# A change to a kernel

A Trainium2 kernel in raw Bass. Each change is traced through the code before it is run; then its result is given, and at the end why.

## The inputs

From the reference program:

~~~python
kernel_name = 'mk_cond_seq_d1_seqx_r2_a1fec1'
~~~

The reference program's inputs, by name, type and shape:

~~~text
x: float32 [32, 128, 512]
cond_1024: float32 [32, 512]
mask_BxSxSx11_ik0: int32 [32, 128, 128, 11]
L0_cond_W_self: float32 [512, 1024]
L0_cond_b_self: float32 [512]
L0_cond_w_bias: float32 [11]
L0_cond_b_bias: float32 []
L0_cond_Wq: float32 [2, 512, 512]
L0_cond_bq: float32 [2, 512]
L0_cond_Wk: float32 [2, 512, 512]
L0_cond_bk: float32 [2, 512]
L0_cond_Wout: float32 [2, 16, 32, 512]
L0_cond_bout: float32 [2, 512]
~~~

## The kernel

This version passes the check below. Parts that the changes do not touch are left out, as marked.

~~~python
from contextlib import ExitStack
import numpy as np
import concourse.bass as bass
from concourse import mybir
F32 = mybir.dt.float32
F32R = mybir.dt.float32r
I32 = mybir.dt.int32
ALU = mybir.AluOpType
ACT = mybir.ActivationFunctionType
AX_X = mybir.AxisListType.X
P = 128
NEG = -9000000000000000.0
def cond_gat_kernel(nc, xkT, xrT, xT, condT, member, adj, WvT, WqqT, b_self, w_bias, b_bias, WqT, bq, WkT, bk,
                    WoT, bout, v_dram, out):
    B, _, FC, N = xT.shape
    F = FC * P
    G, _, _, GB, R = xrT.shape
    L = w_bias.shape[1]
    M = N - R
    MP, DH, D = 32, 32, 2
    HP = F // (2 * DH)
    NB = N // 32
    TOK, REST, KT = GB * N, GB * R, B * M
    KH = KT // 2
    KB = KT // P
    SCALE = float(1.0 / np.sqrt(DH))
    assert HP == 2 * FC and KT % P == 0 and 4 * MP == P and KH <= 512
    with ExitStack() as ctx:
        def sb(name, shape, dt=F32, where=ctx):
            return where.enter_context(nc.sbuf_tensor(name, shape, dt))
        def sem(name):
            return ctx.enter_context(nc.semaphore(name))
# ... lines 33 to 40 left out
        bself_c, bq_c, bk_c = sb("bself_c", [P, FC]), sb("bq_c", [P, HP]), sb("bk_c", [P, HP])
# ... lines 42 to 58 left out
        sf_hi, sf_lo = sb("sf_hi", [P, FC, GB, N], F32R), sb("sf_lo", [P, FC, GB, N], F32R)
        sf = [sb(f"sf{k}", [P, FC, GB, N]) for k in range(2)]
# ... lines 61 to 72 left out
        SLOTS = 10
# ... lines 74 to 76 left out
        psum = ctx.enter_context(nc.psum_tensor("psum", [P, 8, 512], F32))
        bank = [psum[:, k, :] for k in range(8)]
# ... lines 79 to 92 left out
        xk_rounded, xk_split = sem("xk_rounded"), sem("xk_split")
        xk_paired, xk_summed, kv_sums_done, kv_onehot = sem("xk_paired"), sem("xk_summed"), sem("kv_sums_done"), sem("kv_onehot")
        cond_done, cond_rounded, cond_split = sem("cond_done"), sem("cond_rounded"), sem("cond_split")
        bk_scaled = sem("bk_scaled")
        kv_mm, kv_kept, kv_rounded, kv_split = sem("kv_mm"), sem("kv_kept"), sem("kv_rounded"), sem("kv_split")
        key_mm, key_kept = sem("key_mm"), sem("key_kept")
        val_mm, val_kept = sem("val_mm"), sem("val_kept")
        x_rounded, x_split, x_paired, x_summed = sem("x_rounded"), sem("x_split"), sem("x_paired"), sem("x_summed")
        sums_done, onehot_done = sem("sums_done"), sem("onehot_done")
        sf_mm, sf_kept, sf_rounded, sf_split, kv_filled = sem("sf_mm"), sem("sf_kept"), sem("sf_rounded"), sem("sf_split"), sem("kv_filled")
        q_mm, q_kept = sem("q_mm"), sem("q_kept")
        adj_step, comb_done = sem("adj_step"), sem("comb_done")
        aff_done, s_done, s_added, s_maxed, s_shifted, s_exped = (sem("aff_done"), sem("s_done"), sem("s_added"),
                                                                  sem("s_maxed"), sem("s_shifted"), sem("s_exped"))
        s_summed, s_inverted, w_done, wt_done = sem("s_summed"), sem("s_inverted"), sem("w_done"), sem("wt_done")
        pv_done, sf_added, result_done = sem("pv_done"), sem("sf_added"), sem("result_done")
        SMALLS = 6
        NKV, NKEY, NVAL = 2 * FC, 2 * HP, D * KB
        WV, WQQ, WK, WO, WQ = 0, 4, 8, 16, 24
        LOADS = 32
        def split_index(load):
            return load if load < WQQ else load - FC
        def key_unit(i):
            pair, k = divmod(i, 4)
            return 2 * pair + k % 2, k // 2
        def early_bank(u):
            return u % 6
        def early_freed(u):
            if u < NKV:
                return kv_rounded, u + 1
            if u < NKV + NKEY:
                return key_kept, u - NKV + 1
            return val_kept, u - NKV - NKEY + 1
        MAIN = [("sum", 0, 0)]
        for g in range(G):
            ahead = 2 if g > 0 else 5
            MAIN += [("self", g, o) for o in range(FC)] + [("query", g, o) for o in range(ahead)]
            MAIN += [("sum", g + 1, 0)] * (g + 1 < G) + [("query", g, o) for o in range(ahead, HP * (1 + (g == G - 1)))]
        def query_span(g, o):
            if g < G - 1:
                return o, slice(0, TOK)
            half, hp = divmod(o, HP)
            return hp, slice(half * TOK // 2, (half + 1) * TOK // 2)
        def main_bank(u):
            return bank[MAIN.index(u) % 3]
        def main_freed(u):
            kind, g, o = u
            if kind == "sum":
                return onehot_done, g + 1
            if kind == "self":
                return sf_rounded, g * FC + o + 1
            return q_kept, g * HP + o + 1
        block = ctx.enter_context(nc.Block())
        @block.sync
        def _(sp):
            def load_weight(i):
                slot = i % SLOTS
                if i >= SLOTS:
                    old = i - SLOTS
                    if WQQ <= old < WK:
                        sp.wait_ge(cond_done, 1)
                    else:
                        sp.wait_ge(w_split, split_index(old) + 1)
                if i < WQQ:
                    src = WvT[i * P:(i + 1) * P, :]
# ... lines 158 to 169 left out
            def load_raw(g, h):
                if g > 0:
                    sp.wait_ge(x_split, (g - 1) * 2 + h + 1)
                    sp.wait_ge(x_paired, (g - 1) * 2 + h + 1)
                sp.dma_start(x_raw[:, h].rearrange("p c (b r) -> p c b r", b=2),
                             xrT[g, :, :, 2 * h:2 * h + 2, :]).then_inc(raw_full[h], 16)
            def load_adj(g, k):
                if g * 2 + k > 0:
                    sp.wait_ge(adj_step, (g * 2 + k - 1) * 5 + 3)
                sp.dma_start(adj_sb[:].rearrange("p a l -> p (a l)"), adj[g, k]).then_inc(adj_full, 16)
            def spread_comb(g, k):
                sp.wait_ge(comb_done, g * 2 + k + 1)
                if g > 1:
                    sp.wait_ge(s_added, (g - 1) * GB)
                for b2 in range(2):
                    for e in range(2):
                        sp.dma_start(comb[g % 2][e * 2 * MP:(e + 1) * 2 * MP, 2 * k + b2, :],
                                     comb_c[k][b2 * 2 * MP:(b2 + 1) * 2 * MP, :]).then_inc(comb_full[g % 2], 16)
            def v_slot(e, d, odd):
                row = (2 * (e ^ odd) + d) * MP
                return v_bd[row:row + MP].rearrange("p b (h q) f -> p (b h) q f", q=2)[:, :, odd, e * DH:(e + 1) * DH]
            def load_values(g):
                if g > 0:
                    sp.wait_ge(pv_done, g * GB)
                for d in range(D):
                    for e in range(2):
                        for odd in range(2):
                            sp.dma_start(v_slot(e, d, odd)[0:M],
                                         v_dram[d, e, odd].rearrange("(m b) c -> m b c", b=B)
                                         [:, g * GB:(g + 1) * GB, :].rearrange("m b (h f) -> m (b h) f", f=DH)
                                         ).then_inc(v_full, 16)
            def load_res(g, b):
                i = g * GB + b
                if i >= 2:
                    sp.wait_ge(stored[b % 2], i // 2 * 16)
                sp.dma_start(x_res[:, b % 2], xT[i]).then_inc(xres_full[b % 2], 16)
            def store(g, b):
                i = g * GB + b
                sp.wait_ge(result_done, i + 1)
                sp.dma_start(out[i], x_res[:, b % 2]).then_inc(stored[b % 2], 16)
# ... lines 210 to 216 left out
            sp.dma_start(ind[:], member).then_inc(small_full, 16)
            sp.dma_start(bself_c[:], b_self).then_inc(small_full, 16)
            sp.dma_start(bq_c[:], bq).then_inc(small_full, 16)
            sp.dma_start(bk_c[:], bk).then_inc(small_full, 16)
# ... lines 221 to 235 left out
            load_raw(1, 1)
            load_adj(1, 0)
            for i in range(NVAL):
                d, r = divmod(i, KB)
                sp.wait_ge(val_kept, i + 1)
                sp.dma_start(v_dram[d, :, :, r * P:(r + 1) * P, :].rearrange("e q p c -> p (e q) c"),
                             v_out[i % 2].rearrange("p (k c) -> p k c", k=4)).then_inc(v_out_free[i % 2], 16)
            load_res(0, 0)
            load_res(0, 1)
            spread_comb(1, 0)
            load_adj(1, 1)
            sp.wait_ge(v_zeroed, 1)
            for d in range(D):
                for e in range(2):
                    for odd in range(2):
                        sp.dma_start(v_slot(e, d, odd)[M:M + 1], bout[d, e, odd:odd + 1]).then_inc(bout_full, 16)
            for k in range(2):
                sp.wait_ge(v_out_free[k], 16 * (NVAL // 2))
            load_values(0)
            load_raw(2, 0)
            load_raw(2, 1)
            spread_comb(1, 1)
            for g in range(G):
                n = g + 1
                if g > 0:
                    store(g - 1, 3)
                    load_res(g, 0)
                    load_res(g, 1)
                if n + 1 < G:
                    load_adj(n + 1, 0)
                store(g, 0)
# ... lines 267 to 284 left out
        def _(pe):
            def three_pass(ps, a_hi, a_lo, b_hi, b_lo, ready=None, close=True):
                for c in range(FC):
                    if ready is not None:
                        ready(c)
                    nc.tensor.matmul(ps, a_hi(c), b_hi(c), start=(c == 0), stop=False)
                    nc.tensor.matmul(ps, a_hi(c), b_lo(c), start=False, stop=False)
                    mm = nc.tensor.matmul(ps, a_lo(c), b_hi(c), start=False, stop=(close and c == FC - 1))
                return mm
            def early(u):
                if u >= 6:
                    pe.wait_ge(*early_freed(u - 6))
                return bank[early_bank(u)]
            def kv_main(h, o, ready=None):
                cols, toks = slice(o * P, (o + 1) * P), slice(h * KH, (h + 1) * KH)
                three_pass(early(h * FC + o)[:, 0:KH], lambda c: wv_hi[:, c, cols], lambda c: wv_lo[:, c, cols],
                           lambda c: xk_hi[:, c, toks], lambda c: xk_lo[:, c, toks], ready, close=False)
            def kv_cond(h, o):
                if o == 0:
                    pe.wait_ge(cond_split, 1)
                    pe.wait_ge(kv_onehot, h + 1)
                nc.tensor.matmul(bank[early_bank(h * FC + o)][:, 0:KH], cvec[:, o * P:(o + 1) * P],
                                 onehot[:, h * KH:(h + 1) * KH], start=False, stop=True).then_inc(kv_mm, 1)
            def kv_sums(h):
                pe.wait_ge(xk_summed, h + 1)
                if h == 0:
                    pe.wait_ge(ones_ready, 1)
                    pe.wait_ge(bank_zeroed, 1)
                else:
                    pe.wait_ge(kv_onehot, 1)
                nc.tensor.matmul(bank[6][:, 0:KH], ones[:], x_pair[:, 0:KH], start=True, stop=True
                                 ).then_inc(kv_sums_done, 1)
            def split_of(load):
                return lambda c: pe.wait_ge(w_split, split_index(load) + c + 1)
            def first_ready(c):
                pe.wait_ge(xk_split, c + 1)
                pe.wait_ge(w_split, split_index(WV) + c + 1)
# ... lines 322 to 326 left out
            for c in range(FC):
                pe.wait_ge(stage_full[WQQ + c], 16)
                mm = nc.tensor.matmul(bank[7], cond_sb[:, c, :], stage[WQQ + c][:], start=(c == 0), stop=(c == FC - 1))
            mm.then_inc(cond_done, 1)
            kv_main(0, 3)
            for o in range(FC):
                kv_cond(0, o)
            pe.wait_ge(xk_split, FC + 1)
            kv_main(1, 0)
            kv_main(1, 1)
# ... lines 337 to 343 left out
            for i in range(NKEY):
                hp, h = key_unit(i)
                cols, toks = slice(hp * P, (hp + 1) * P), slice(h * KH, (h + 1) * KH)
                if i in (0, 2):
                    pe.wait_ge(kv_split, (h + 1) * FC)
                three_pass(early(NKV + i)[:, 0:KH], lambda c: wk_hi[:, c, cols], lambda c: wk_lo[:, c, cols],
                           lambda c: kv_hi[:, c, toks], lambda c: kv_lo[:, c, toks],
                           split_of(WK + hp // FC * FC) if h == 0 and hp % FC == 0 else None).then_inc(key_mm, 1)
            for i in range(NVAL):
                d, r = divmod(i, KB)
                toks = slice(r * P, (r + 1) * P)
                three_pass(early(NKV + NKEY + i), lambda c: kv_hi[:, c, toks], lambda c: kv_lo[:, c, toks],
                           lambda c: wo_hi[d][:, c, :], lambda c: wo_lo[d][:, c, :],
                           split_of(WO + d * FC) if r == 0 else None).then_inc(val_mm, 1)
            def fresh(u):
                i = MAIN.index(u)
                if i >= 3:
                    pe.wait_ge(*main_freed(MAIN[i - 3]))
                else:
                    last = max(v for v in range(NKV + NKEY + NVAL) if early_bank(v) == i)
                    pe.wait_ge(*early_freed(last))
                return main_bank(u)
            def sums(g):
                ps = fresh(("sum", g, 0))
                pe.wait_ge(x_summed, (g + 1) * 2)
                nc.tensor.matmul(ps[:, 0:REST], ones[:], x_sum[:], start=True, stop=True).then_inc(sums_done, 1)
            def self_features(g, o):
                ps = fresh(("self", g, o))[:, 0:REST]
                cols = slice(o * P, (o + 1) * P)
                if o == 0:
                    pe.wait_ge(x_split, (g + 1) * 2)
                three_pass(ps, lambda c: wv_hi[:, c, cols], lambda c: wv_lo[:, c, cols],
                           lambda c: x_hi[:, c, :], lambda c: x_lo[:, c, :], close=False)
                if o == 0:
                    pe.wait_ge(onehot_done, g + 1)
                nc.tensor.matmul(ps, cvec[:, cols], onehot[:, 0:REST], start=False, stop=True).then_inc(sf_mm, 1)
            def queries(g, o):
                hp, toks = query_span(g, o)
                ps = fresh(("query", g, o))[:, 0:toks.stop - toks.start]
                cols = slice(hp * P, (hp + 1) * P)
                if o == 0:
                    pe.wait_ge(sf_split, (g + 1) * FC)
                three_pass(ps, lambda c: wq_hi[:, c, cols], lambda c: wq_lo[:, c, cols],
                           lambda c: sf_hi[:, c].rearrange("p b n -> p (b n)")[:, toks],
                           lambda c: sf_lo[:, c].rearrange("p b n -> p (b n)")[:, toks],
                           split_of(WQ + o // FC * FC) if g == 0 and o % FC == 0 else None).then_inc(q_mm, 1)
            def scores(g, b):
                i = g * GB + b
                if b == 0:
                    pe.wait_ge(q_kept, (g + 1) * HP)
                elif g == G - 1 and b == GB // 2:
                    pe.wait_ge(q_kept, (g + 2) * HP)
                if i >= 2:
                    pe.wait_ge(s_done, i - 1)
                else:
                    pe.wait_ge(val_kept, NVAL)
                for hp in range(HP):
                    cols = slice(hp // 2 * N, (hp // 2 + 1) * N)
                    for j in range(4):
                        to = (j ^ (hp % 2 * 2)) * MP
                        mm = nc.tensor.matmul(aff[b % 2][to:to + M, hp % 2, cols], kT[j * MP:(j + 1) * MP, hp, i * M:(i + 1) * M],
                                              qT[j * MP:(j + 1) * MP, hp, b * N:(b + 1) * N], start=True, stop=True)
                mm.then_inc(aff_done, 1)
            def attend(g, b):
                i = g * GB + b
                pe.wait_ge(wt_done, i + 1)
                if b == 0:
                    pe.wait_ge(v_full, (g + 1) * 16 * 8)
                    if g == 0:
                        pe.wait_ge(bout_full, 16 * 8)
                if i > 0:
                    pe.wait_ge(sf_added, i)
                for hp in range(HP):
                    rows = slice(hp % 2 * 2 * DH, (hp % 2 + 1) * 2 * DH)
                    mm = nc.tensor.matmul(out_ps[rows, hp // 2 * N:(hp // 2 + 1) * N], v_bd[:, b, hp, :],
                                          wT[i % 2][:, hp % 2 * (HP // 2) + hp // 2, :], start=True, stop=True)
                mm.then_inc(pv_done, 1)
            sums(0)
            for o in range(FC):
                self_features(0, o)
            for o in range(5):
                queries(0, o)
            sums(1)
            for o in range(5, HP):
                queries(0, o)
            for g in range(G - 1):
                n = g + 1
                scores(g, 0)
                self_features(n, 0)
                self_features(n, 1)
                scores(g, 1)
                self_features(n, 2)
                self_features(n, 3)
# ... lines 437 to 460 left out
            queries(n, HP + 1)
            scores(n, 1)
            attend(g, 2)
            queries(n, HP + 2)
            queries(n, HP + 3)
            attend(g, 3)
            for o in range(HP + 4, 2 * HP):
                queries(n, o)
            scores(n, 2)
            attend(n, 0)
            scores(n, 3)
            attend(n, 1)
            attend(n, 2)
            attend(n, 3)
        @block.scalar
        def _(act):
            def round_weight(i):
                act.wait_ge(stage_full[i % SLOTS], (i // SLOTS + 1) * 16)
                nc.scalar.activation(weight_hi(i), stage[i % SLOTS][:], ACT.Copy).then_inc(w_rounded, 1)
            def weight_hi(i):
# ... lines 481 to 489 left out
            def kv_out(u):
                h, o = divmod(u, FC)
                toks = slice(h * KH, (h + 1) * KH)
                act.wait_ge(kv_mm, u + 1)
                ps = bank[early_bank(u)][:, 0:KH]
                nc.scalar.activation(sf_kv[:, o, toks], ps, ACT.Identity, bias=bself_c[:, o:o + 1]).then_inc(kv_kept, 1)
                nc.scalar.activation(kv_hi[:, o, toks], ps, ACT.Identity, bias=bself_c[:, o:o + 1]).then_inc(kv_rounded, 1)
            def key_out(i):
                hp, h = key_unit(i)
                act.wait_ge(key_mm, i + 1)
                dst = kT[:, hp, :].rearrange("p (b m) -> p m b", m=M)[:, h * (M // 2):(h + 1) * (M // 2), :]
                nc.scalar.activation(dst, bank[early_bank(NKV + i)][:, 0:KH].rearrange("p (m b) -> p m b", b=B),
                                     ACT.Identity, bias=bk_c[:, hp:hp + 1], scale=SCALE).then_inc(key_kept, 1)
            def value_out(i):
                act.wait_ge(val_mm, i + 1)
                if i >= 2:
                    act.wait_ge(v_out_free[i % 2], i // 2 * 16)
                nc.scalar.activation(v_out[i % 2], bank[early_bank(NKV + NKEY + i)], ACT.Copy).then_inc(val_kept, 1)
            def round_x(g, h):
                act.wait_ge(raw_full[h], (g + 1) * 16)
                if g > 0:
                    act.wait_ge(sf_mm, g * FC)
                nc.scalar.activation(x_hi[:, :, h * 2 * R:(h + 1) * 2 * R], x_raw[:, h], ACT.Copy).then_inc(x_rounded, 1)
            def fill_kv(g):
                src = sf_kv[:].rearrange("p c (m b) -> p c b m", b=B)[:, :, g * GB:(g + 1) * GB, :]
                if g == 0:
                    act.wait_ge(val_mm, NVAL)
                else:
                    act.wait_ge(q_mm, g * HP)
                if g > 1:
                    act.wait_ge(result_done, (g - 1) * GB)
                nc.scalar.activation(sf[g % 2][:, :, :, 0:M], src, ACT.Copy).then_inc(kv_filled, 1)
                nc.scalar.activation(sf_hi[:, :, :, 0:M], src, ACT.Copy).then_inc(kv_filled, 1)
            def self_out(g, o):
                act.wait_ge(sf_mm, g * FC + o + 1)
                ps = main_bank(("self", g, o))[:, 0:REST].rearrange("p (b r) -> p b r", b=GB)
                nc.scalar.activation(sf[g % 2][:, o, :, M:N], ps, ACT.Identity, bias=bself_c[:, o:o + 1]).then_inc(sf_kept, 1)
                nc.scalar.activation(sf_hi[:, o, :, M:N], ps, ACT.Identity, bias=bself_c[:, o:o + 1]).then_inc(sf_rounded, 1)
            def query_out(g, o):
                act.wait_ge(q_mm, g * HP + o + 1)
                if o == 0 and g > 0:
                    act.wait_ge(aff_done, g * GB)
                hp, toks = query_span(g, o)
                nc.scalar.activation(qT[:, hp, toks], main_bank(("query", g, o))[:, 0:toks.stop - toks.start], ACT.Identity,
                                     bias=bq_c[:, hp:hp + 1]).then_inc(q_kept, 1)
            def exponent(g, b):
                i = g * GB + b
                act.wait_ge(s_shifted, i + 1)
                nc.scalar.activation(s[i % 3][:, :, 0:M], s[i % 3][:, :, 0:M], ACT.Exp).then_inc(s_exped, 1)
            for c in range(FC):
                act.wait_ge(xk_full[c], 16)
                nc.scalar.activation(xk_hi[:, c, 0:KH], xk_raw[:, c, 0:KH], ACT.Copy).then_inc(xk_rounded, 1)
                round_weight(WV + c)
            act.wait_ge(xk_full[FC], 16)
            nc.scalar.activation(xk_hi[:, :, KH:KT], xk_raw[:, :, KH:KT], ACT.Copy).then_inc(xk_rounded, 1)
            round_weight(WK)
            round_weight(WK + 1)
            act.wait_ge(cond_done, 1)
            nc.scalar.activation(cvec[:], bank[7], ACT.Copy).then_inc(cond_rounded, 1)
            round_weight(WK + 2)
            round_weight(WK + 3)
            act.wait_ge(small_full, 16 * SMALLS)
            for u in range(FC):
                kv_out(u)
            round_weight(WK + 4)
            for u in range(FC, NKV):
                kv_out(u)
                if u < NKV - 1:
                    round_weight(WK + 5 + u - FC)
            act.wait_ge(bk_scaled, 1)
            for i in range(NKEY):
                key_out(i)
# ... lines 562 to 593 left out
                round_x(n + 1, 1)
                query_out(n, 0)
                query_out(n, 1)
                exponent(g, 2)
                query_out(n, 2)
                exponent(g, 3)
                for o in range(3, HP):
                    query_out(n, o)
            g, n = G - 2, G - 1
            for o in range(4):
                query_out(n, o)
            exponent(g, 2)
            query_out(n, 4)
            query_out(n, 5)
            exponent(g, 3)
            for o in range(6, HP + 4):
                query_out(n, o)
            exponent(n, 0)
            query_out(n, HP + 4)
            query_out(n, HP + 5)
            exponent(n, 1)
            query_out(n, HP + 6)
            query_out(n, HP + 7)
            exponent(n, 2)
            exponent(n, 3)
        @block.vector
        def _(dve):
            def split_weight(i):
                j = split_index(i)
                dve.wait_ge(w_rounded, j + 1)
                if i < WQQ:
                    lo, hi = wv_lo[:, i, :], wv_hi[:, i, :]
                elif i < WO:
                    half, c = divmod(i - WK, FC)
                    lo, hi = wk_lo[:, c, half * F:(half + 1) * F], wk_hi[:, c, half * F:(half + 1) * F]
                elif i < WQ:
                    lo, hi = wo_lo[(i - WO) // FC][:, (i - WO) % FC, :], wo_hi[(i - WO) // FC][:, (i - WO) % FC, :]
                else:
                    half, c = divmod(i - WQ, FC)
                    lo, hi = wq_lo[:, c, half * F:(half + 1) * F], wq_hi[:, c, half * F:(half + 1) * F]
                nc.vector.tensor_tensor(lo, stage[i % SLOTS][:], hi.bitcast(F32), ALU.subtract).then_inc(w_split, 1)
            def kv_mark(h):
                dve.wait_ge(kv_sums_done, h + 1)
                if h == 0:
                    dve.wait_ge(small_full, 16 * SMALLS)
                nc.vector.scalar_tensor_tensor(
                    out=onehot[:, h * KH:(h + 1) * KH].rearrange("p (m b) -> p m b", b=B),
                    in0=bank[6][:, 0:KH].rearrange("p (m b) -> p m b", b=B), scalar=0.0,
                    in1=ind[:].unsqueeze(1).broadcast_to([P, M // 2, B]),
                    op0=ALU.not_equal, op1=ALU.mult).then_inc(kv_onehot, 1)
            def kv_low(u):
                h, o = divmod(u, FC)
                toks = slice(h * KH, (h + 1) * KH)
                dve.wait_ge(kv_rounded, u + 1)
                dve.wait_ge(kv_kept, u + 1)
                nc.vector.tensor_tensor(kv_lo[:, o, toks], sf_kv[:, o, toks], kv_hi[:, o, toks].bitcast(F32),
                                        ALU.subtract).then_inc(kv_split, 1)
            def edge_count(g, k):
                i = g * 2 + k
                dve.wait_ge(adj_full, (i + 1) * 16)
                nc.vector.tensor_reduce(count[:], adj_sb[:], AX_X, ALU.add).then_inc(adj_step, 1)
            def edge_weight(g, k):
                i = g * 2 + k
                dve.wait_ge(adj_step, i * 5 + 1)
                nc.vector.tensor_tensor(adj_sb[:].bitcast(F32), adj_sb[:],
                                        wb_r[:].unsqueeze(1).broadcast_to([P, NB * M, L]), ALU.mult).then_inc(adj_step, 1)
            def edge_bias(g, k):
# ... lines 661 to 663 left out
                dve.wait_ge(adj_step, i * 5 + 2)
                nc.vector.tensor_reduce(comb_c[k][:], adj_sb[:].bitcast(F32), AX_X, ALU.add).then_inc(adj_step, 1)
                nc.vector.tensor_scalar(count[:], count[:], 0.0, NEG, ALU.is_le, ALU.mult).then_inc(adj_step, 1)
                dve.wait_ge(adj_step, i * 5 + 4)
                nc.vector.scalar_tensor_tensor(out=comb_c[k][:], in0=comb_c[k][:], scalar=bb_r[:, 0:1], in1=count[:],
                                               op0=ALU.add, op1=ALU.add).then_inc(comb_done, 1)
                dve.wait_ge(comb_done, i + 1)
                dve.nop().then_inc(adj_step, 1)
            def combine(g, k):
                edge_count(g, k)
                edge_weight(g, k)
                edge_bias(g, k)
            def mark(g):
                dve.wait_ge(sums_done, g + 1)
                if g > 0:
                    dve.wait_ge(sf_mm, g * FC)
                else:
                    dve.wait_ge(kv_mm, NKV)
                nc.vector.scalar_tensor_tensor(
                    out=onehot[:, 0:REST].rearrange("p (b r) -> p b r", b=GB),
                    in0=main_bank(("sum", g, 0))[:, 0:REST].rearrange("p (b r) -> p b r", b=GB), scalar=0.0,
                    in1=ind[:, g * GB:(g + 1) * GB].unsqueeze(2).broadcast_to([P, GB, R]),
                    op0=ALU.not_equal, op1=ALU.mult).then_inc(onehot_done, 1)
            def self_low(g, o):
                dve.wait_ge(sf_rounded, g * FC + o + 1)
                dve.wait_ge(kv_filled, (g + 1) * 2)
                nc.vector.tensor_tensor(sf_lo[:, o], sf[g % 2][:, o], sf_hi[:, o].bitcast(F32), ALU.subtract
                                        ).then_inc(sf_split, 1)
            def turn_scores(g, b):
                i = g * GB + b
                dve.wait_ge(aff_done, i + 1)
                if i >= 3:
                    dve.wait_ge(w_done, i - 2)
                else:
                    dve.wait_ge(w_split, LOADS - FC)
                nc.vector.transpose(s[i % 3][:].rearrange("p a m -> p (a m)"), aff[b % 2].rearrange("p a n -> p (a n)")
                                    ).then_inc(s_done, 1)
            def top(g, b):
                i = g * GB + b
                dve.wait_ge(s_added, i + 1)
                nc.vector.tensor_reduce(t_red[i % 3][:], s[i % 3][:, :, 0:M], AX_X, ALU.max).then_inc(s_maxed, 1)
            def total(g, b):
                i = g * GB + b
                dve.wait_ge(s_exped, i + 1)
                nc.vector.tensor_reduce(t_red[i % 3][:], s[i % 3][:, :, 0:M], AX_X, ALU.add).then_inc(s_summed, 1)
            def invert(g, b):
                i = g * GB + b
                dve.wait_ge(s_summed, i + 1)
                nc.vector.reciprocal(t_red[i % 3][:], t_red[i % 3][:]).then_inc(s_inverted, 1)
            def turn_weights(g, b):
                i = g * GB + b
                dve.wait_ge(w_done, i + 1)
                if i >= 2:
                    dve.wait_ge(pv_done, i - 1)
                else:
                    dve.wait_ge(v_out_free[i], 16 * (NVAL // 2))
                nc.vector.transpose(wT[i % 2][:].rearrange("p h n -> p (h n)"), w[i % 2][:].rearrange("p a m -> p (a m)")
                                    ).then_inc(wt_done, 1)
            def add_heads(g, b):
                i = g * GB + b
                dve.wait_ge(pv_done, i + 1)
                own = sf[g % 2][:, :, b, :]
                nc.vector.tensor_tensor(own, out_ps.rearrange("p (c n) -> p c n", c=FC), own, ALU.add).then_inc(sf_added, 1)
            def result(g, b):
                i = g * GB + b
                dve.wait_ge(sf_added, i + 1)
                dve.wait_ge(xres_full[b % 2], (i // 2 + 1) * 16)
                slot = x_res[:, b % 2]
                nc.vector.scalar_tensor_tensor(out=slot, in0=sf[g % 2][:, :, b, :], scalar=0.0, in1=slot, op0=ALU.max,
                                               op1=ALU.add).then_inc(result_done, 1)
            nc.vector.memset(bank[6], 0.0).then_inc(bank_zeroed, 1)
            for c in range(FC):
                split_weight(WV + c)
            dve.wait_ge(small_full, 16 * SMALLS)
            nc.vector.tensor_scalar(bk_c[:], bk_c[:], SCALE, None, ALU.mult).then_inc(bk_scaled, 1)
            kv_mark(0)
            dve.wait_ge(cond_rounded, 1)
# ... lines 741 to 751 left out
                    split_weight(WK + 5 + u - FC)
            for i in range(FC):
                split_weight(WO + i)
            combine(0, 0)
            for i in range(FC, 2 * FC):
                split_weight(WO + i)
            combine(0, 1)
            for i in range(8):
                split_weight(WQ + i)
            combine(1, 0)
            mark(0)
            for o in range(FC):
                self_low(0, o)
            combine(1, 1)
            mark(1)
            for g in range(G - 1):
                n = g + 1
                if g > 0:
                    add_heads(g - 1, 3)
                    result(g - 1, 3)
                turn_scores(g, 0)
                top(g, 0)
                self_low(n, 0)
                turn_scores(g, 1)
                total(g, 0)
                self_low(n, 1)
                invert(g, 0)
                top(g, 1)
                self_low(n, 2)
                turn_weights(g, 0)
                turn_scores(g, 2)
                self_low(n, 3)
                total(g, 1)
                add_heads(g, 0)
                invert(g, 1)
                result(g, 0)
                turn_scores(g, 3)
                top(g, 2)
                turn_weights(g, 1)
                top(g, 3)
                if n + 1 == G:
# ... lines 793 to 809 left out
                result(g, 2)
            g, n = G - 2, G - 1
            total(g, 2)
            add_heads(g, 1)
            invert(g, 2)
            total(g, 3)
            result(g, 1)
            invert(g, 3)
            turn_weights(g, 2)
            turn_scores(n, 0)
            turn_weights(g, 3)
            top(n, 0)
            turn_scores(n, 1)
            add_heads(g, 2)
            result(g, 2)
            total(n, 0)
            invert(n, 0)
            top(n, 1)
            add_heads(g, 3)
            result(g, 3)
            turn_weights(n, 0)
            total(n, 1)
            invert(n, 1)
            turn_weights(n, 1)
            turn_scores(n, 2)
            add_heads(n, 0)
            result(n, 0)
            turn_scores(n, 3)
            top(n, 2)
            add_heads(n, 1)
            result(n, 1)
            top(n, 3)
            total(n, 2)
            invert(n, 2)
            total(n, 3)
            turn_weights(n, 2)
            invert(n, 3)
            add_heads(n, 2)
            turn_weights(n, 3)
            result(n, 2)
            add_heads(n, 3)
            result(n, 3)
        @block.gpsimd
        def _(pool):
            def x_low(g, h):
                cols = slice(h * 2 * R, (h + 1) * 2 * R)
                pool.wait_ge(x_rounded, g * 2 + h + 1)
                nc.gpsimd.tensor_tensor(x_lo[:, :, cols], x_raw[:, h], x_hi[:, :, cols].bitcast(F32), ALU.subtract
                                        ).then_inc(x_split, 1)
            def x_fold(g, h):
                i = g * 2 + h
                pair = x_pair[:, 0:4 * R].rearrange("p (c t) -> p c t", c=2)
                pool.wait_ge(raw_full[h], (g + 1) * 16)
                if i == 0:
                    pool.wait_ge(kv_sums_done, 2)
                else:
                    pool.wait_ge(x_summed, i)
                nc.gpsimd.tensor_tensor(pair, x_raw[:, h, 0:2], x_raw[:, h, 2:4], ALU.add).then_inc(x_paired, 1)
                pool.wait_ge(x_paired, i + 1)
                if g > 0:
                    pool.wait_ge(sums_done, g)
                nc.gpsimd.tensor_tensor(x_sum[:, h * 2 * R:(h + 1) * 2 * R], pair[:, 0], pair[:, 1], ALU.add
                                        ).then_inc(x_summed, 1)
            def add_comb(g, b):
                i = g * GB + b
                pool.wait_ge(s_done, i + 1)
                if b == 0:
                    pool.wait_ge(comb_full[g % 2], (g // 2 + 1) * 8 * 16)
                view = s[i % 3][:, :, 0:M].rearrange("p (h q) m -> p h q m", h=HP)
                nc.gpsimd.tensor_tensor(
                    view, view,
                    comb[g % 2][:, b, :].rearrange("p (q m) -> p q m", q=NB).unsqueeze(1).broadcast_to([P, HP, NB, M]),
                    ALU.add).then_inc(s_added, 1)
            def shift(g, b):
                i = g * GB + b
                pool.wait_ge(s_maxed, i + 1)
                nc.gpsimd.tensor_tensor(s[i % 3][:, :, 0:M], s[i % 3][:, :, 0:M],
                                        t_red[i % 3][:].unsqueeze(2).broadcast_to([P, HP * NB, M]),
                                        ALU.subtract).then_inc(s_shifted, 1)
            def normalise(g, b):
                i = g * GB + b
                pool.wait_ge(s_inverted, i + 1)
                if i >= 2:
                    pool.wait_ge(wt_done, i - 1)
                nc.gpsimd.tensor_tensor(w[i % 2][:, :, 0:M], s[i % 3][:, :, 0:M],
                                        t_red[i % 3][:].unsqueeze(2).broadcast_to([P, HP * NB, M]),
                                        ALU.mult).then_inc(w_done, 1)
            nc.gpsimd.memset(ones[:], 1.0).then_inc(ones_ready, 1)
            for c in range(FC):
                pool.wait_ge(xk_rounded, c + 1)
                nc.gpsimd.tensor_tensor(xk_lo[:, c, 0:KH], xk_raw[:, c, 0:KH], xk_hi[:, c, 0:KH].bitcast(F32),
                                        ALU.subtract).then_inc(xk_split, 1)
            pair = x_pair[:].rearrange("p (c t) -> p c t", c=2)
            for h in range(2):
                cols = slice(h * KH, (h + 1) * KH)
                if h == 1:
                    pool.wait_ge(xk_rounded, FC + 1)
                    nc.gpsimd.tensor_tensor(xk_lo[:, :, cols], xk_raw[:, :, cols], xk_hi[:, :, cols].bitcast(F32),
                                            ALU.subtract).then_inc(xk_split, 1)
                    pool.wait_ge(kv_sums_done, 1)
                nc.gpsimd.tensor_tensor(pair, xk_raw[:, 0:2, cols], xk_raw[:, 2:4, cols], ALU.add).then_inc(xk_paired, 1)
                pool.wait_ge(xk_paired, h + 1)
                nc.gpsimd.tensor_tensor(pair[:, 0], pair[:, 0], pair[:, 1], ALU.add).then_inc(xk_summed, 1)
            for h in range(2):
                x_low(0, h)
                x_fold(0, h)
            pool.wait_ge(key_mm, NKEY)
            nc.gpsimd.memset(v_bd[:], 0.0).then_inc(v_zeroed, 1)
            pool.wait_ge(w_split, LOADS - FC)
            for k in range(2):
                nc.gpsimd.memset(w[k][:], 0.0).then_inc(w_zeroed, 1)
            pool.wait_ge(w_zeroed, 2)
            for k in range(2):
                nc.gpsimd.memset(w[k][:, :, M:M + 1], 1.0).then_inc(w_preset, 1)
            pool.wait_ge(w_preset, 2)
            for h in range(2):
                x_fold(1, h)
                x_low(1, h)
            for h in range(2):
                x_fold(2, h)
            for g in range(G - 1):
                n = g + 1
                add_comb(g, 0)
                shift(g, 0)
                add_comb(g, 1)
                normalise(g, 0)
                shift(g, 1)
                if n + 1 < G:
                    x_low(n + 1, 0)
                add_comb(g, 2)
                normalise(g, 1)
                add_comb(g, 3)
                shift(g, 2)
                shift(g, 3)
                if n + 1 < G:
                    x_low(n + 1, 1)
                normalise(g, 2)
                if n + 2 < G:
                    x_fold(n + 2, 0)
                normalise(g, 3)
                if n + 2 < G:
                    x_fold(n + 2, 1)
            g = G - 1
            add_comb(g, 0)
            shift(g, 0)
            add_comb(g, 1)
            normalise(g, 0)
            shift(g, 1)
            normalise(g, 1)
            add_comb(g, 2)
            shift(g, 2)
            add_comb(g, 3)
            normalise(g, 2)
            shift(g, 3)
            normalise(g, 3)
_GROUPS = 8
def kernel(**inputs):
    import numpy as _np
    import concourse.bacc as _bacc
    from concourse import mybir as _mybir
    from concourse.bass_utils import run_bass_kernel_spmd as _run
    x = _np.asarray(inputs["x"])
    cond = _np.asarray(inputs["cond_1024"])
    adj = _np.asarray(inputs["mask_BxSxSx11_ik0"])
    W_self = _np.asarray(inputs["L0_cond_W_self"])
    b_self = _np.asarray(inputs["L0_cond_b_self"])
    w_bias = _np.asarray(inputs["L0_cond_w_bias"])
    b_bias = _np.asarray(inputs["L0_cond_b_bias"])
    Wq, bq = _np.asarray(inputs["L0_cond_Wq"]), _np.asarray(inputs["L0_cond_bq"])
    Wk, bk = _np.asarray(inputs["L0_cond_Wk"]), _np.asarray(inputs["L0_cond_bk"])
    Wout, bout = _np.asarray(inputs["L0_cond_Wout"]), _np.asarray(inputs["L0_cond_bout"])
    B, N, F = x.shape
    G, GB, M = _GROUPS, B // _GROUPS, 20
    D, L = Wq.shape[0], adj.shape[-1]
    FC, HP = F // 128, F // 64
    xT = x.reshape(B, N, FC, 128).transpose(0, 3, 2, 1)
    xk = x[:, :M].transpose(1, 0, 2).reshape(2, M // 2 * B, FC, 128).transpose(0, 3, 2, 1)
    xr = x[:, M:].reshape(G, GB, N - M, FC, 128).transpose(0, 4, 3, 1, 2)
    both = _np.stack([adj[:, :, :M, :], adj[:, :M, :, :].transpose(0, 2, 1, 3)], axis=1)
    both = both.reshape(G, 2, 2, D, N // 32, 32, M, L).transpose(0, 1, 2, 3, 5, 4, 6, 7)
    both = both.reshape(G, 2, 128, N // 32 * M * L)
    def by_pair(a):
        return a.reshape(D, HP, 2, 32).transpose(2, 0, 3, 1).reshape(128, HP)
    def pair_columns(a):
        return a.reshape(D, HP, 2, 32, F).transpose(4, 1, 2, 0, 3).reshape(F, D * F)
    member = _np.zeros((128, B), _np.float32)
    for _i in range(B):
        member[_i, _i] = member[B + _i, _i] = 1.0
    cond4 = _np.zeros((F, 128), _np.float32)
    cond4[:, :B] = cond.T
    cond4[:, B:2 * B] = cond.T
    bout2 = bout.reshape(D, 1, HP // 2, 2, 2, 32).transpose(0, 4, 3, 1, 2, 5)
    bout2 = _np.broadcast_to(bout2, (D, 2, 2, GB, HP // 2, 32)).reshape(D, 2, 2, GB * HP // 2, 32)
    named = {
        "xkT": xk, "xrT": xr, "xT": xT, "condT": cond4, "member": member, "adj": both,
        "WvT": W_self[:, :F].T, "WqqT": W_self[:, F:].T,
        "b_self": b_self.reshape(FC, 128).T, "w_bias": w_bias.reshape(1, L), "b_bias": b_bias.reshape(1, 1),
        "WqT": pair_columns(Wq), "bq": by_pair(bq), "WkT": pair_columns(Wk), "bk": by_pair(bk),
        "WoT": Wout.reshape(D, HP // 2, 2, 2, 32, F).transpose(0, 5, 3, 2, 1, 4).reshape(D, F, F),
        "bout": bout2,
    }
    nc = _bacc.Bacc("TRN2", target_bir_lowering=False, num_devices=1, dynamic_dma_scratch_size=1024)
    arrays, args = {}, []
    for name, a in named.items():
        a = _np.ascontiguousarray(a)
        arrays[f"in_{name}_dram"] = a
        args.append(nc.dram_tensor(f"in_{name}_dram", a.shape, _mybir.dt.from_np(a.dtype), kind="ExternalInput").ap())
    args.append(nc.dram_tensor("v_dram", (D, 2, 2, B * M, F // 4), _mybir.dt.float32, kind="Internal").ap())
    args.append(nc.dram_tensor("out_dram", xT.shape, _mybir.dt.float32, kind="ExternalOutput").ap())
    cond_gat_kernel(nc, *args)
    r = _run(nc, [arrays], core_ids=[0])
    return _np.ascontiguousarray(r.results[0]["out_dram"].transpose(0, 3, 2, 1)).reshape(B, N, F)
~~~

## The check

Each version is built for the chip and then run in the instruction-level simulator with its race detector on. The run must end, and the outputs must be finite and agree with the reference within bounds. A version can fail by a data race, a semaphore race, a deadlock, NaN or inf, wrong values, a read of memory that it has not written, or a refusal by the build. The simulator fills memory that was never written with NaN and refuses most reads of bytes that still belong to an earlier tile.

## Change 1, to the kernel above

~~~diff
--- before.py
+++ after.py
@@ -99,7 +99,8 @@
         val_mm, val_kept = sem("val_mm"), sem("val_kept")
         x_rounded, x_split, x_paired, x_summed = sem("x_rounded"), sem("x_split"), sem("x_paired"), sem("x_summed")
         sums_done, onehot_done = sem("sums_done"), sem("onehot_done")
-        sf_mm, sf_kept, sf_rounded, sf_split, kv_filled = sem("sf_mm"), sem("sf_kept"), sem("sf_rounded"), sem("sf_split"), sem("kv_filled")
+        sf_mm, sf_kept, sf_rounded, sf_split, kv_filled, kv_lowered = (
+            sem("sf_mm"), sem("sf_kept"), sem("sf_rounded"), sem("sf_split"), sem("kv_filled"), sem("kv_lowered"))
         q_mm, q_kept = sem("q_mm"), sem("q_kept")
         adj_step, comb_done = sem("adj_step"), sem("comb_done")
         aff_done, s_done, s_added, s_maxed, s_shifted, s_exped = (sem("aff_done"), sem("s_done"), sem("s_added"),
@@ -125,7 +126,7 @@
             return val_kept, u - NKV - NKEY + 1
         MAIN = [("sum", 0, 0)]
         for g in range(G):
-            ahead = 2 if g > 0 else 5
+            ahead = 2 if g > 0 else 0
             MAIN += [("self", g, o) for o in range(FC)] + [("query", g, o) for o in range(ahead)]
             MAIN += [("sum", g + 1, 0)] * (g + 1 < G) + [("query", g, o) for o in range(ahead, HP * (1 + (g == G - 1)))]
         def query_span(g, o):
@@ -140,7 +141,7 @@
             if kind == "sum":
                 return onehot_done, g + 1
             if kind == "self":
-                return sf_rounded, g * FC + o + 1
+                return sf_split, g * FC + o + 1
             return q_kept, g * HP + o + 1
         block = ctx.enter_context(nc.Block())
         @block.sync
@@ -242,8 +243,6 @@
                              v_out[i % 2].rearrange("p (k c) -> p k c", k=4)).then_inc(v_out_free[i % 2], 16)
             load_res(0, 0)
             load_res(0, 1)
-            spread_comb(1, 0)
-            load_adj(1, 1)
             sp.wait_ge(v_zeroed, 1)
             for d in range(D):
                 for e in range(2):
@@ -254,6 +253,8 @@
             load_values(0)
             load_raw(2, 0)
             load_raw(2, 1)
+            spread_comb(1, 0)
+            load_adj(1, 1)
             spread_comb(1, 1)
             for g in range(G):
                 n = g + 1
@@ -358,7 +359,10 @@
             def fresh(u):
                 i = MAIN.index(u)
                 if i >= 3:
-                    pe.wait_ge(*main_freed(MAIN[i - 3]))
+                    old = MAIN[i - 3]
+                    pe.wait_ge(*main_freed(old))
+                    if old[0] == "self":
+                        pe.wait_ge(sf_kept, old[1] * FC + old[2] + 1)
                 else:
                     last = max(v for v in range(NKV + NKEY + NVAL) if early_bank(v) == i)
                     pe.wait_ge(*early_freed(last))
@@ -383,6 +387,7 @@
                 cols = slice(hp * P, (hp + 1) * P)
                 if o == 0:
                     pe.wait_ge(sf_split, (g + 1) * FC)
+                    pe.wait_ge(kv_lowered, g + 1)
                 three_pass(ps, lambda c: wq_hi[:, c, cols], lambda c: wq_lo[:, c, cols],
                            lambda c: sf_hi[:, c].rearrange("p b n -> p (b n)")[:, toks],
                            lambda c: sf_lo[:, c].rearrange("p b n -> p (b n)")[:, toks],
@@ -421,10 +426,8 @@
             sums(0)
             for o in range(FC):
                 self_features(0, o)
-            for o in range(5):
-                queries(0, o)
             sums(1)
-            for o in range(5, HP):
+            for o in range(HP):
                 queries(0, o)
             for g in range(G - 1):
                 n = g + 1
@@ -467,8 +470,8 @@
             for o in range(HP + 4, 2 * HP):
                 queries(n, o)
             scores(n, 2)
+            scores(n, 3)
             attend(n, 0)
-            scores(n, 3)
             attend(n, 1)
             attend(n, 2)
             attend(n, 3)
@@ -523,8 +526,13 @@
             def self_out(g, o):
                 act.wait_ge(sf_mm, g * FC + o + 1)
                 ps = main_bank(("self", g, o))[:, 0:REST].rearrange("p (b r) -> p b r", b=GB)
-                nc.scalar.activation(sf[g % 2][:, o, :, M:N], ps, ACT.Identity, bias=bself_c[:, o:o + 1]).then_inc(sf_kept, 1)
+                last = o == FC - 1
+                if not last:
+                    nc.scalar.activation(sf[g % 2][:, o, :, M:N], ps, ACT.Identity, bias=bself_c[:, o:o + 1]).then_inc(sf_kept, 1)
                 nc.scalar.activation(sf_hi[:, o, :, M:N], ps, ACT.Identity, bias=bself_c[:, o:o + 1]).then_inc(sf_rounded, 1)
+                if last:
+                    act.wait_ge(sf_split, (g + 1) * FC)
+                    nc.scalar.activation(sf[g % 2][:, o, :, M:N], ps, ACT.Identity, bias=bself_c[:, o:o + 1]).then_inc(sf_kept, 1)
             def query_out(g, o):
                 act.wait_ge(q_mm, g * HP + o + 1)
                 if o == 0 and g > 0:
@@ -600,20 +608,18 @@
                 for o in range(3, HP):
                     query_out(n, o)
             g, n = G - 2, G - 1
-            for o in range(4):
+            for o in range(3):
                 query_out(n, o)
             exponent(g, 2)
+            query_out(n, 3)
             query_out(n, 4)
-            query_out(n, 5)
             exponent(g, 3)
-            for o in range(6, HP + 4):
+            for o in range(5, HP + 4):
                 query_out(n, o)
             exponent(n, 0)
-            query_out(n, HP + 4)
-            query_out(n, HP + 5)
             exponent(n, 1)
-            query_out(n, HP + 6)
-            query_out(n, HP + 7)
+            for o in range(HP + 4, 2 * HP):
+                query_out(n, o)
             exponent(n, 2)
             exponent(n, 3)
         @block.vector
@@ -686,9 +692,10 @@
                     op0=ALU.not_equal, op1=ALU.mult).then_inc(onehot_done, 1)
             def self_low(g, o):
                 dve.wait_ge(sf_rounded, g * FC + o + 1)
-                dve.wait_ge(kv_filled, (g + 1) * 2)
-                nc.vector.tensor_tensor(sf_lo[:, o], sf[g % 2][:, o], sf_hi[:, o].bitcast(F32), ALU.subtract
-                                        ).then_inc(sf_split, 1)
+                ps = main_bank(("self", g, o))[:, 0:REST].rearrange("p (b r) -> p b r", b=GB)
+                nc.vector.scalar_tensor_tensor(out=sf_lo[:, o, :, M:N], in0=ps, scalar=bself_c[:, o:o + 1],
+                                               in1=sf_hi[:, o, :, M:N].bitcast(F32), op0=ALU.add, op1=ALU.subtract
+                                               ).then_inc(sf_split, 1)
             def turn_scores(g, b):
                 i = g * GB + b
                 dve.wait_ge(aff_done, i + 1)
@@ -758,12 +765,12 @@
             combine(0, 1)
             for i in range(8):
                 split_weight(WQ + i)
-            combine(1, 0)
             mark(0)
             for o in range(FC):
                 self_low(0, o)
+            mark(1)
+            combine(1, 0)
             combine(1, 1)
-            mark(1)
             for g in range(G - 1):
                 n = g + 1
                 if g > 0:
@@ -779,8 +786,8 @@
                 top(g, 1)
                 self_low(n, 2)
                 turn_weights(g, 0)
+                self_low(n, 3)
                 turn_scores(g, 2)
-                self_low(n, 3)
                 total(g, 1)
                 add_heads(g, 0)
                 invert(g, 1)
@@ -816,36 +823,36 @@
             result(g, 1)
             invert(g, 3)
             turn_weights(g, 2)
+            turn_weights(g, 3)
             turn_scores(n, 0)
-            turn_weights(g, 3)
-            top(n, 0)
             turn_scores(n, 1)
             add_heads(g, 2)
+            top(n, 0)
             result(g, 2)
-            total(n, 0)
-            invert(n, 0)
             top(n, 1)
             add_heads(g, 3)
+            total(n, 0)
             result(g, 3)
-            turn_weights(n, 0)
+            invert(n, 0)
             total(n, 1)
             invert(n, 1)
+            turn_weights(n, 0)
             turn_weights(n, 1)
             turn_scores(n, 2)
+            turn_scores(n, 3)
             add_heads(n, 0)
+            top(n, 2)
             result(n, 0)
-            turn_scores(n, 3)
-            top(n, 2)
+            top(n, 3)
             add_heads(n, 1)
             result(n, 1)
-            top(n, 3)
             total(n, 2)
             invert(n, 2)
             total(n, 3)
+            invert(n, 3)
             turn_weights(n, 2)
-            invert(n, 3)
+            turn_weights(n, 3)
             add_heads(n, 2)
-            turn_weights(n, 3)
             result(n, 2)
             add_heads(n, 3)
             result(n, 3)
@@ -870,6 +877,10 @@
                     pool.wait_ge(sums_done, g)
                 nc.gpsimd.tensor_tensor(x_sum[:, h * 2 * R:(h + 1) * 2 * R], pair[:, 0], pair[:, 1], ALU.add
                                         ).then_inc(x_summed, 1)
+            def kv_low(g):
+                pool.wait_ge(kv_filled, (g + 1) * 2)
+                nc.gpsimd.tensor_tensor(sf_lo[:, :, :, 0:M], sf[g % 2][:, :, :, 0:M], sf_hi[:, :, :, 0:M].bitcast(F32),
+                                        ALU.subtract).then_inc(kv_lowered, 1)
             def add_comb(g, b):
                 i = g * GB + b
                 pool.wait_ge(s_done, i + 1)
@@ -915,20 +926,23 @@
                 x_fold(0, h)
             pool.wait_ge(key_mm, NKEY)
             nc.gpsimd.memset(v_bd[:], 0.0).then_inc(v_zeroed, 1)
+            for h in range(2):
+                x_fold(1, h)
             pool.wait_ge(w_split, LOADS - FC)
             for k in range(2):
                 nc.gpsimd.memset(w[k][:], 0.0).then_inc(w_zeroed, 1)
+            kv_low(0)
             pool.wait_ge(w_zeroed, 2)
             for k in range(2):
                 nc.gpsimd.memset(w[k][:, :, M:M + 1], 1.0).then_inc(w_preset, 1)
             pool.wait_ge(w_preset, 2)
             for h in range(2):
-                x_fold(1, h)
                 x_low(1, h)
             for h in range(2):
                 x_fold(2, h)
             for g in range(G - 1):
                 n = g + 1
+                kv_low(n)
                 add_comb(g, 0)
                 shift(g, 0)
                 add_comb(g, 1)
@@ -938,11 +952,15 @@
                     x_low(n + 1, 0)
                 add_comb(g, 2)
                 normalise(g, 1)
-                add_comb(g, 3)
-                shift(g, 2)
-                shift(g, 3)
                 if n + 1 < G:
+                    add_comb(g, 3)
+                    shift(g, 2)
+                    shift(g, 3)
                     x_low(n + 1, 1)
+                else:
+                    shift(g, 2)
+                    add_comb(g, 3)
+                    shift(g, 3)
                 normalise(g, 2)
                 if n + 2 < G:
                     x_fold(n + 2, 0)
@@ -950,18 +968,13 @@
                 if n + 2 < G:
                     x_fold(n + 2, 1)
             g = G - 1
-            add_comb(g, 0)
-            shift(g, 0)
-            add_comb(g, 1)
-            normalise(g, 0)
-            shift(g, 1)
-            normalise(g, 1)
-            add_comb(g, 2)
-            shift(g, 2)
-            add_comb(g, 3)
-            normalise(g, 2)
-            shift(g, 3)
-            normalise(g, 3)
+            for b in range(0, GB, 2):
+                add_comb(g, b)
+                add_comb(g, b + 1)
+                shift(g, b)
+                shift(g, b + 1)
+                normalise(g, b)
+                normalise(g, b + 1)
 _GROUPS = 8
 def kernel(**inputs):
     import numpy as _np
~~~

### Trace

1. The hunks, in order.
   - New semaphore `kv_lowered`. `MAIN` gets `ahead` 0 for g=0. A "self" bank is freed by `sf_split`.
   - sync: `spread_comb(1, 0)` and `load_adj(1, 1)` move behind `load_raw(2, 1)`.
   - tensor: `fresh` adds a wait on `sf_kept`, `queries` a wait on `kv_lowered`. `sums(1)` precedes all queries(0). `scores(n, 3)` precedes `attend(n, 0)`.
   - scalar: the last `self_out` writes `sf_hi`, waits for `sf_split`, then writes `sf`. The tail is reordered.
   - vector: `self_low` reads PSUM and writes `sf_lo[..., M:N]`. `mark(1)`, `self_low(n, 3)` and the tail move.
   - gpsimd: new `kv_low(g)` writes `sf_lo[..., 0:M]`. `x_fold(1, h)` and the tail move.

2. Banks. `MAIN` is now sum0 at 0, self(0,0..3) at 1..4, sum1 at 5, queries(0,0..7) at 6..13, self(1,0..3) at 14..17, query(1,0), (1,1) at 18, 19 and sum2 at 20. PE issues `sums(0)`, four selfs, `sums(1)`, eight queries, which matches. sum1 takes bank 2 and waits for self(0,1): `sf_split` 2, `sf_kept` 2. Query(0,1), index 7, waits for self(0,3): `sf_split` 4 and `sf_kept` 4. Query(0,2), index 8, waits `onehot_done` 2, from `mark(1)`, which now stands before `combine(1, 0)`. Self(1,3), index 17, waits for index 14, `sf_split` 5. The lists agree.

3. Can ACT and DVE collide on a self bank? The Trainium skill's PSUM page makes even two reads of one bank and quadrant a collision. For o<3 ACT issues `sf_kept`, then `sf_rounded`; ScalarE is strict FIFO and DVE waits `sf_rounded >= g*FC+o+1`. For o=3 the `sf_hi` read comes first, DVE reads, and ACT reads again only after `act.wait_ge(sf_split, (g + 1) * FC)`. PE's reuse waits for both engines. No overlapping pair remains.

4. Is the new DVE operand set legal and right? One tensor comes from PSUM, one from SBUF, the scalar is `bself_c[:, o:o + 1]`, and the output is SBUF of shape [P, GB, R]. The result (ps + bias) − hi equals the old `sf` − `sf_hi`. `small_full` was awaited early on DVE. Pool's `kv_low` has SBUF operands only, all [P, FC, GB, M].

5. Who writes `sf_lo`, and who still reads it? Columns M:N come from DVE, 0:M from Pool; `queries` at o=0 waits `sf_split >= (g+1)*FC` and `kv_lowered >= g+1`, so both parts are present. `self_low` dropped its `kv_filled` wait; may it overwrite `sf_lo` under queries(g)? `sf_rounded` for n comes from ACT after `sf_mm` of n, whose matmuls follow all of queries(g) in program order, and matmuls complete in that order. Pool's write for n waits `kv_filled >= (n+1)*2`, and `fill_kv(n)` waits `q_mm >= n*HP`. Both overwrites are ordered.

6. `sf` lost a DVE reader that had waited for `kv_filled`. `add_heads(g, 0)` reads and writes `sf[g % 2]`; are the fills and the late o=3 write done? `kv_low` completes before `kv_lowered`, then queries(g), `q_kept`, scores, `aff_done` and finally `pv_done`. The late `sf_kept` write precedes `query_out` on the FIFO ScalarE, and PE also waits for it in `fresh`. `fill_kv(g+2)` still waits for `result_done`. `sf_hi` is rewritten only after queries that waited for both low parts.

7. Startup. Pool runs `v_bd` memset, `x_fold(1, h)` (waits `sums_done` 1, from `sums(0)`, which needs no later Pool work), `w_split >= 28`, then `kv_low(0)`. Could queries(0) wait for a split that waits for queries? DVE splits all eight WQ loads before `mark(0)`, as it did when `self_low(0, ...)` had to precede every query, so their rounding precedes `query_out(0, 0)`. `mark(1)` needs `sums_done` 2, hence `x_summed` 4, hence `load_raw(1, ...)`, issued earlier on sync.

8. Does sync stall at `load_raw(2, 0)`? It wants `x_split` 3 and `x_paired` 3. `x_low(1, 0)` needs `round_x(1, 0)`, which needs `sf_mm` 4. Pool always put x_low(1) before `add_comb(0, 0)`, so that rounding cannot sit behind an exponent. DVE meanwhile waits in `combine(1, 1)` for `adj_full` 64; `load_adj(1, 1)` wants `adj_step` 13, from `combine(1, 0)`. Nothing in the x chain needs `combine(1, 1)`. The stall is finite.

9. Steady loop, g=3, n=4. Pool starts with `kv_low(4)`, waiting `kv_filled` 10; `fill_kv(4)` wants `q_mm` 32 and `result_done` 12. DVE does result(2,3) before `turn_scores(3, 0)`, and its `wt_done` input was normalised earlier on Pool. The ACT position of `fill_kv(n)` against `exponent(g, 0)` is left out (562 to 593). Likewise ACT's last `self_out(n, 3)` waits for `self_low(n, 3)`, behind `turn_weights(g, 0)`, hence behind `exponent(g, 0)`; that order is unprinted. No cycle is shown by the printed lines.

10. Tail, G=8, n=7, items 28..31. `turn_scores(n, 0)` and `(n, 1)` want `w_done` 26 and 27, normalised in group 6. ACT `exponent(n, 1)` needs `top(n, 1)`, after `add_heads(g, 2)`; attend(6,2) follows `scores(n, 1)` on PE. Then `add_heads(g, 3)` wants attend(6,3), behind queries 10 and 11, whose banks need queries 7 and 8 kept, both before `exponent(n, 0)`. Query 15 needs query 12 kept, after `exponent(n, 1)`. `turn_scores(n, 3)` wants `w_done` 29, normalise(7,0), preceded on Pool by shifts 0 and 1 whose tops are done. `scores(n, 3)` wants `s_done` 30, two turned. `normalise(n, 2)` wants `wt_done` 29, and both turn_weights precede it. It unwinds.

11. Remaining reuse. Slot `s[31 % 3]` and its `t_red` are guarded by `w_done` 29. In group 6, `shift(g, 2)` before `add_comb(g, 3)` waits for top(6,2), which needs only add_comb(6,2). One extra semaphore is small.

12. Weighing. No race or wrong value follows from the printed lines. The riskiest new access is ACT's late read of the o=3 bank beside DVE's read, closed by `act.wait_ge(sf_split, (g + 1) * FC)`. The residual risk is a cycle through the unprinted ACT order. The forecast is a pass.

Verdict before the run: it passes the check (chance of passing: 83 in 100).

### Result

The version passed the check. It also gave the right result on a Trainium2 chip.

## Why change 1 passed

A near version failed with a data race:

~~~text
PsumBankConflict: PSUM bank conflict (core 0): DVE READ(psum) and the earlier Activation READ(psum) both use PSUM bank 1, partitions 0-31, and nothing orders them: the earlier instruction is Activation instruction #82 and engine DVE is only synchronized with Activation instructions through #81.
Prior Instruction I-4046 : ACT Activation out=[dt.float32@sf0_set+20:[[2048, 128], [128, 4], [1, 108]]] in=[dt.float32@psum_set+512:[[4096, 128], [1, 432]], dt.float32@bself_c_set:[[4, 128], [1, 1]], 1, 0] func=ActivationFunctionType.Identity  update:S[sf_kept]++1
[cut]
~~~

From that version to this one:

~~~diff
--- before.py
+++ after.py
@@ -527,6 +527,11 @@
                 act.wait_ge(sf_mm, g * FC + o + 1)
                 ps = main_bank(("self", g, o))[:, 0:REST].rearrange("p (b r) -> p b r", b=GB)
+                last = o == FC - 1
+                if not last:
+                    nc.scalar.activation(sf[g % 2][:, o, :, M:N], ps, ACT.Identity, bias=bself_c[:, o:o + 1]).then_inc(sf_kept, 1)
                 nc.scalar.activation(sf_hi[:, o, :, M:N], ps, ACT.Identity, bias=bself_c[:, o:o + 1]).then_inc(sf_rounded, 1)
-                nc.scalar.activation(sf[g % 2][:, o, :, M:N], ps, ACT.Identity, bias=bself_c[:, o:o + 1]).then_inc(sf_kept, 1)
+                if last:
+                    act.wait_ge(sf_split, (g + 1) * FC)
+                    nc.scalar.activation(sf[g % 2][:, o, :, M:N], ps, ACT.Identity, bias=bself_c[:, o:o + 1]).then_inc(sf_kept, 1)
             def query_out(g, o):
                 act.wait_ge(q_mm, g * HP + o + 1)
~~~

`self_low` now reads the "self" bank from PSUM on DVE, while ACT reads that bank twice in `self_out`. The PSUM page decides the case: two engines on the same bank and quadrant at once collide, reads included. The checker asks that the pair be ordered.

In the near version ACT issued the `sf_hi` read with `sf_rounded` first and the `sf` read with `sf_kept` second. DVE waits only for `sf_rounded`, so the second read was unordered. The message names that pair: DVE READ against Activation #82, which updates `sf_kept`, with DVE synchronized only through #81. `psum_set+512` is bank 1 and `sf0_set+20` is o=0, so the tile is self(0,0).

This version puts the `sf` read first when o is below 3. ScalarE is strict FIFO, so the later `sf_rounded` covers both reads. For o=3 the `sf_hi` read stays first, and `act.wait_ge(sf_split, (g + 1) * FC)` holds the `sf` read until DVE has finished all four `self_low` reads of that group. The message shows only o=0; the near version had the o=3 read without its wait too, but no message for that tile is shown.

The trace in hindsight. The forecast was right, and step 3 decided it: it names the pair of engines in the near run's message and the order of ACT's two reads that closes it for o below 3. Step 11 is false in saying top(6,2) "needs only add_comb(6,2)": on DVE it also stands behind `add_heads(g, 0)`, `result(g, 0)` and `turn_scores(g, 3)`, the last waiting for `w_done` 25, which `normalise(6, 0)` gives earlier on Pool. The conclusion there stands. The bank indices of step 2 and the semaphore values of steps 7 to 10 recount correctly. Step 9 left the ACT order of `fill_kv(n)` and `self_out(n, 3)` against `exponent(g, 0)` open, since those lines are left out; the run shows no deadlock there.

To carry over. When a second engine starts reading a PSUM bank, check that its wait covers every read the first engine makes of that bank, and that any read left for later waits for the second engine to finish.
